# A change to a kernel

A Trainium2 kernel in raw Bass. Each change is traced through the code before it is run; then its result is given, and at the end why.

## The inputs

The reference program's inputs, by name, type and shape:

~~~text
L0_attn_x: float32 [1, 2048, 512]
L0_attn_ln1_g: float32 [512]
L0_attn_ln1_b: float32 [512]
L0_attn_ln2_g: float32 [512]
L0_attn_ln2_b: float32 [512]
L0_attn_tm_decay: float32 [512]
L0_attn_tm_first: float32 [512]
L0_attn_tm_mk: float32 [1, 1, 512]
L0_attn_tm_mv: float32 [1, 1, 512]
L0_attn_tm_mr: float32 [1, 1, 512]
L0_attn_Wk: float32 [512, 512]
L0_attn_Wv: float32 [512, 512]
L0_attn_Wr: float32 [512, 512]
L0_attn_Wo: float32 [512, 512]
L0_attn_cm_mk: float32 [1, 1, 512]
L0_attn_cm_mr: float32 [1, 1, 512]
L0_attn_Wkey: float32 [2048, 512]
L0_attn_Wval: float32 [512, 2048]
L0_attn_Wcr: float32 [512, 512]
L0_ffn_w_gate_up: float32 [4096, 512]
L0_ffn_w_down: float32 [512, 2048]
~~~

## The kernel

This version passes the check below. Parts that the changes do not touch are left out, as marked.

~~~python
from contextlib import ExitStack
import concourse.bass as bass
from concourse import mybir
ALU = mybir.AluOpType
ACT = mybir.ActivationFunctionType
F32 = mybir.dt.float32
F32R = mybir.dt.float32r
P = 128
H = 512
INNER = 2048
TOKENS = 2048
KT = H // P
BT = 512
BLOCKS = TOKENS // BT
SUBS = BT // P
EPS = 1e-5
# ... lines 17 to 32 left out
PAIRS = BLOCKS // 2
KEY_UNITS = INNER // (2 * P)
GATE_UNITS = INNER // P
KEYS = PAIRS * KEY_UNITS
UNITS = KEYS + PAIRS * GATE_UNITS
FIRST = (0, KEY_UNITS, KEYS, KEYS + GATE_UNITS)
# ... lines 39 to 45 stand in the diff
A11, A12, A22, S1, S2, S3, S4 = range(SEVEN)
B11, B21, B22, T4, T1, T2, T3 = range(SEVEN)
MADE_ORDER = (B11, T3, T2, B21, T1, T4, B22)
def stage_of(u):
    return max(n for n in range(STAGE_COUNT) if FIRST[n] <= u)
def stage_start(u):
    return u in FIRST
def is_key(u):
    return u < KEYS
def chunk_of(u):
# ... lines 56 to 67 stand in the diff
    g, b = divmod(h, 2)
# ... lines 69 to 77 stand in the diff
    x_blocks = x.rearrange("o (b s p) h -> (o b) p s h", p=P, s=SUBS)
    out_blocks = out.rearrange("o (b s p) h -> (o b) p s h", p=P, s=SUBS)
    with ExitStack() as ctx:
        def sb(name, shape, dt=F32):
            return ctx.enter_context(nc.sbuf_tensor(name, shape, dt))
        def sem(name):
            return ctx.enter_context(nc.semaphore(name))
        ident = sb("ident", [P, P])
# ... lines 86 to 88 left out
        moments = sb("moments", [P, SUBS, 6])
        stats1 = sb("stats1", [P, BLOCKS, SUBS, 2])
        stats2 = sb("stats2", [P, SUBS, 2])
        var_eps = sb("var_eps", [P, 2, SUBS])
        rstd1 = sb("rstd1", [P, BLOCKS, 2, SUBS])
        rstd2 = sb("rstd2", [P, SUBS])
        minus_half = sb("minus_half", [P, 2, SUBS])
        TILE = 4 * BT
        AT_OPERAND = 0
        AT_WEIGHTS = AT_OPERAND + BLOCKS * KT * 2 * TILE
        AT_FEAT = AT_WEIGHTS + 16 * 2 * TILE
        AT_RESID = AT_FEAT + 4 * KT * BLOCKS * (1 + BT)
# ... lines 101 to 106 left out
        def at(name, offset, shape, dt=F32):
            return nc.alloc_sbuf_tensor_at(name, shape, dt, offset=base + offset)
        operand = at("operand", AT_OPERAND, [P, BLOCKS, KT, 2, BT], F32R)
        weights = at("weights", AT_WEIGHTS, [P, 16, 2, 512], F32R)
        feat = at("feat", AT_FEAT, [P, KT, BLOCKS, 1 + BT])
        resid = at("resid", AT_RESID, [P, BLOCKS, SUBS, H])
        made = at("made", AT_MADE, [P, RING, BT])
        staging = at("staging", AT_STAGING, [P, STAGES, 512])
        e2 = at("e2", AT_E2, [P, BT])
        ROW = 2 * TILE
        LEFT = 2 * SEVEN * HALF * 4
        combo = at("combo", AT_OPERAND, [P, SEVEN, 2, 2, BT], F32R)
        raw = [at("raw0", AT_OPERAND + SEVEN * 4 * TILE, [P, KT, BT]),
               at("raw1", AT_WEIGHTS + 12 * ROW, [P, KT, BT])]
# ... lines 121 to 131 stand in the diff
        bank = [ctx.enter_context(nc.psum_tensor(f"bank{i}", [P, 512], F32)) for i in range(8)]
        A, B = bank[:4], bank[4:]
# ... lines 134 to 139 stand in the diff
            return early(item) if item < EARLY else staging[:, item % STAGES, :]
        def token_tile(b, s):
            return feat[:, s, b, 1:1 + BT]
        def place(kind, b, k, part):
            if kind == "cr" and b == BLOCKS - 1:
                return last_cr[:, k, part, :]
            if kind == "cr":
                return weights[:, (ROW_K, ROW_V)[b % 2] + k, part, :]
            return operand[:, slot_of(kind, b), k, part, :]
        def combined(c, k):
            return {B11: raw[0][:, k, :], T2: raw[0][:, k, :], B21: raw[0][:, k + 2, :], T4: raw[0][:, k + 2, :],
                    T1: raw[1][:, k, :], B22: raw[1][:, k + 2, :], T3: extra[:, k, :]}[c]
        def made_at(n):
            return made[:, n % RING, :]
# ... lines 154 to 159 left out
        x1_kept = [sem(f"x1_kept{b}") for b in range(BLOCKS)]
        gate_kept = [sem(f"gate_kept{b}") for b in range(BLOCKS)]
# ... lines 162 to 165 left out
        ln_moments, ln_stats, ln_var = sem("ln_moments"), sem("ln_stats"), sem("ln_var")
        ln_rstd, half_set = sem("ln_rstd"), sem("half_set")
# ... lines 168 to 174 left out
        g_e2, g_done = sem("g_e2"), sem("g_done")
        xn_ready, o_psum, x1_ready = sem("xn_ready"), sem("o_psum"), sem("x1_ready")
        z2_ready, t2_psum, h2_ready = sem("z2_ready"), sem("t2_psum"), sem("h2_ready")
# ... lines 178 to 183 stand in the diff
        p1, p2, p3, p4, p5, p6, p7 = (sem(f"product{n}") for n in range(1, 8))
        x_copied, seventh_copied = sem("x_copied"), sem("seventh_copied")
        z_seeded, v_summed = sem("z_seeded"), sem("v_summed")
        silu_done, gated = sem("silu_done"), sem("gated")
# ... lines 188 to 194 stand in the diff
        def silu_by(u, n):
            return (4 * u if is_key(u) else 4 * KEYS + 2 * (u - KEYS)) + n + 1
        KEY_TILES = ((0, 0), (0, 1), (1, 1), (1, 0))
        block = ctx.enter_context(nc.Block())
        @block.sync
        def _(sp):
            def load(item, source):
                if item >= EARLY + STAGES:
                    sp.wait_ge(item_done, item - STAGES + 1)
                sp.dma_start(staging[:, item % STAGES, :], source).then_inc(staged[item % STAGES], 16)
            def load_early(items):
                for item in items:
                    sp.dma_start(early(item), wts[item]).then_inc(early_loaded[item], 16)
            def load_x_again(b):
                sp.wait_ge(op_made, operand_at("v", b) + KT)
                sp.dma_start(feat[:, :, b, 1:1 + BT], x_blocks[b]).then_inc(x_again[b], 16)
            def keep_x1(b):
                sp.wait_ge(x_onto[b], 16)
                sp.dma_start(kept_x1[b], resid[:, b]).then_inc(x1_kept[b], 16)
            def keep_gate(b):
                sp.wait_ge(sr_ready, SUBS * (b + 1))
                sp.dma_start(kept_gate[b], feat[:, :, b % 2, 1:1 + BT]).then_inc(gate_kept[b], 16)
            def load_quart(u):
# ... lines 218 to 227 stand in the diff
                        sp.wait_ge(cr_psum, SUBS * BLOCKS)
                    else:
                        sp.wait_ge(right_lo, t - 1)
                    n = t % (2 * KEY_UNITS) if t < 2 * KEYS else 2 * KEY_UNITS + (t - 2 * KEYS) % GATE_UNITS
                    sp.dma_start(tall_staged[t % 2][:], tall[n]).then_inc(tall_loaded[t % 2], 16)
# ... lines 233 to 245 stand in the diff
            sp.dma_start(ident[:], identity).then_inc(ident_loaded, 16)
            load_early(range(ITEM_R, ITEM_K))
            sp.dma_start(resid[:, 1], x_blocks[1]).then_inc(x_loaded[0], 16)
            load_early(range(ITEM_K, ITEM_V))
            for b in range(2, BLOCKS):
                sp.dma_start(resid[:, b], x_blocks[b]).then_inc(x_loaded[b - 1], 16)
# ... lines 252 to 263 left out
            keep_gate(1)
            keep_x1(3)
            keep_gate(2)
# ... lines 267 to 289 stand in the diff
            def three_passes(acc, left, right, first, last):
                pe.matmul(acc, left(0), right(0), start=first, stop=False)
                pe.matmul(acc, left(0), right(1), start=False, stop=False)
                return pe.matmul(acc, left(1), right(0), start=False, stop=last)
            def product(acc, u, a, c, fresh):
                if stage_start(u):
                    pe.wait_ge(combo_lo, 2 * (SEVEN * stage_of(u) + MADE_ORDER.index(c) + 1))
                wts_of = left[u % 2]
                for k in range(2):
                    hi, lo = (wts_of[:, part, a, k * P:(k + 1) * P] for part in range(2))
                    pe.matmul(acc[:], hi, combo[:, c, k, 0, :], start=fresh and k == 0, stop=False, skip_group_check=True)
                    pe.matmul(acc[:], hi, combo[:, c, k, 1, :], start=False, stop=False, skip_group_check=True)
                    mm = pe.matmul(acc[:], lo, combo[:, c, k, 0, :], start=False, stop=k == 1, skip_group_check=True)
                return mm
            def features(kind, b, item, row, banks, done, bank_free, by_operand, between=None):
                def weight(j, k, part):
                    return weights[:, row + k, part, j * P:(j + 1) * P]
                if by_operand:
                    for k in range(KT):
# ... lines 309 to 316 left out
                        for j in range(KT):
                            mm = pe.matmul(banks[j][:], weight(j, k, 0), place(kind, b, k, 1), start=False,
# ... lines 319 to 323 left out
                else:
                    for j in range(KT):
                        bank_free(j)
                        for k in range(KT):
# ... lines 328 to 330 left out
                            mm = three_passes(banks[j][:], lambda p: weight(j, k, p),
                                              lambda p: place(kind, b, k, p), k == 0, k == KT - 1)
                        mm.then_inc(done, 1)
            def tokens(kind, b, item, row, done, bank_free):
                for s in range(SUBS):
                    bank_free(s)
                    for k in range(KT):
# ... lines 338 to 340 left out
                        mm = three_passes(B[s][:], lambda p: place(kind, b, k, p)[:, s * P:(s + 1) * P],
                                          lambda p: weights[:, row + k, p, :], k == 0, k == KT - 1)
                    mm.then_inc(done, 1)
            def transposes(source, banks, done, bank_free):
                for k in range(KT):
                    bank_free(k)
                    for s in range(SUBS):
                        mm = pe.transpose(banks[k][:, s * P:(s + 1) * P], source(s)[:, k * P:(k + 1) * P], ident[:])
                    mm.then_inc(done, 1)
            def first_norm1():
                for s in range(SUBS):
                    pe.wait_ge(z1_ready, s + 1)
                    for k in range(KT):
                        mm = pe.transpose(A[k][:, s * P:(s + 1) * P], resid[:, 0, s, k * P:(k + 1) * P], ident[:])
# ... lines 355 to 384 left out
            def norm2(b):
# ... lines 386 to 391 left out
                transposes(lambda s: token_tile(b, s), A, t2_psum, bank_free)
            def channel_receptance(b):
                def bank_free(s):
                    if b:
                        pe.wait_ge(sr_ready, SUBS * (b - 1) + s + 1)
# ... lines 397 to 405 stand in the diff
                after = [j for j in range(BLOCKS) if NORM3_AFTER[j] <= n < NORM3_AFTER[j] + SUBS]
                if after:
                    pe.wait_ge(t3_kept, SUBS * after[0] + s + 1)
                elif n >= SUBS:
                    pe.wait_ge(added, n - SUBS + 1)
# ... lines 411 to 417 stand in the diff
                for s in range(SUBS):
# ... lines 419 to 439 stand in the diff
                    pe.wait_ge(silu_done, silu_by(u - 1, 2))
                else:
                    pe.wait_ge(gated, 2 * (u - KEYS))
                product(V, u, S3, T3, True).then_inc(p7, 1)
                some(0)
                pe.wait_ge(x_copied, u + 1)
                product(Y, u, S2, T2, False).then_inc(p6, 1)
                product(X, u, A12, B21, False).then_inc(p2, 1)
                some(1)
                pe.wait_ge(z_seeded, u + 1)
                product(Y, u, S1, T1, False).then_inc(p5, 1)
# ... lines 451 to 453 left out
                product(Y, u, S4, B22, False).then_inc(p3, 1)
# ... lines 455 to 476 left out
            channel_receptance(1)
            norm2(3)
            channel_receptance(2)
# ... lines 480 to 488 stand in the diff
                act.wait_ge(staged[parity], 8 * (item - parity) + (16 - 8 * EARLY))
                act.activation(weights[:, row, 0, :], staging[:, parity, :], ACT.Copy).then_inc(w_hi, 1)
            def early_hi(item, row):
                for k in range(KT):
                    act.wait_ge(early_loaded[item + k], 16)
                    act.activation(weights[:, row + k, 0, :], early(item + k), ACT.Copy).then_inc(w_hi, 1)
# ... lines 495 to 497 left out
            def operand_hi(kind, b, k):
                n = operand_at(kind, b) + k
                act.wait_ge(op_made, n + 1)
                act.activation(place(kind, b, k, 0), made[:, n % RING, :], ACT.Copy).then_inc(op_hi, 1)
# ... lines 502 to 560 left out
            def rest_of_ck(b):
# ... lines 562 to 566 left out
                else:
                    act.wait_ge(combo_lo, 2 * SEVEN)
                for k in range(KT):
                    act.activation(raw[b % 2][:, k, :], feat[:, k, b, 0:BT], ACT.Copy,
                                   scale=rest[:, MIXES["ck"], k:k + 1]).then_inc(ck_rest, 1)
            def channel_receptance(b):
# ... lines 573 to 576 left out
                else:
                    act.wait_ge(gate_kept[b - 2], 16)
                for s in range(SUBS):
                    act.wait_ge(cr_psum, SUBS * b + s + 1)
# ... lines 581 to 594 stand in the diff
                    g, i = t // 2, t % 2
                    act.wait_ge(tall_loaded[i], 16 * (g + 1))
                    if g >= 2:
                        act.wait_ge(out_psum, 2 * SUBS * (g - 1))
                    else:
                        act.wait_ge(cr_psum, SUBS * BLOCKS)
                    act.activation(right[:, g % 2, i, 0, :], tall_staged[i][:], ACT.Copy).then_inc(right_hi, 1)
            def combo_hi_of(stage, c):
                if stage:
                    act.wait_ge(used[c], FIRST[stage])
                else:
                    act.wait_ge(o_psum, SUBS * BLOCKS)
                if c in (T1, T2, T3, T4):
                    act.wait_ge(t_made, 8 * stage + 2 * ((T3, T1, T2, T4).index(c) + 1))
                elif stage < 2:
                    act.wait_ge(ck_made, 2 * KT * (stage + 1))
                else:
                    act.wait_ge(t3_kept, 2 * SUBS * (stage - 1))
# ... lines 613 to 621 stand in the diff
                if u:
                    act.wait_ge(inner_lo, tile - RING + 1)
                else:
                    act.wait_ge(op_lo, OPERANDS)
                act.activation(made_at(tile), source[:], ACT.Silu).then_inc(silu_done, 1)
                if u == 0 and n == 0:
                    act.wait_ge(ck_made, KT * BLOCKS)
                    act.wait_ge(gate_kept[BLOCKS - 2], 16)
                    act.wait_ge(gate_kept[BLOCKS - 1], 16)
                act.wait_ge(silu_done, tile + 1)
                inner_hi_tile(tile, 2 * u + b, i)
            def gate_tile(u, b, source):
                tile = 4 * KEYS + 2 * (u - KEYS) + b
                act.wait_ge(inner_lo, tile - RING + 1)
                act.activation(made_at(tile), source[:], ACT.Silu).then_inc(silu_done, 1)
            def gated_hi(u):
                for b in range(2):
                    n = 2 * (u - KEYS) + b
# ... lines 640 to 648 stand in the diff
                after = stage_of(u + 1) if u + 1 < UNITS and stage_start(u + 1) else None
                act.wait_ge(p1, u + 1)
                if u:
                    act.wait_ge(silu_done, silu_by(u - 1, 3 if is_key(u - 1) else 1))
                else:
                    act.wait_ge(sr_ready, SUBS * BLOCKS)
                act.activation(Y[:], X[:], ACT.Copy).then_inc(x_copied, 1)
                if after is not None:
                    combo_hi_of(after, B11)
# ... lines 658 to 660 left out
                act.activation(seventh[:], V[:], ACT.Copy).then_inc(seventh_copied, 1)
                if u == 0:
                    rest_of_ck(2)
                if u > KEYS:
# ... lines 665 to 684 stand in the diff
                if is_key(u):
                    act.wait_ge(p4, u + 1)
# ... lines 687 to 689 left out
                act.wait_ge(p3, u + 1)
                if is_key(u):
# ... lines 692 to 694 left out
                if after is not None:
# ... lines 696 to 756 left out
        def _(dve):
# ... lines 758 to 784 left out
            def norm_stats(n, tile_of, stats, again=False):
                for s in range(SUBS):
                    dve.bn_stats(moments[:, s, :], tile_of(s)).then_inc(ln_moments, 1)
                for s in range(SUBS):
                    dve.wait_ge(ln_moments, SUBS * n + s + 1)
                    dve.bn_aggr(stats[:, s, :], moments[:, s, :]).then_inc(ln_stats, 1)
                dve.wait_ge(ln_stats, SUBS * (n + 1))
                if again:
                    var_of_both(stats[:, :, 1], slice(None), ln_var)
                else:
                    dve.tensor_scalar(var_eps[:, 0], stats[:, :, 1], EPS, None, ALU.add).then_inc(ln_var, 1)
# ... lines 796 to 861 left out
            def output(b, tiles=range(SUBS)):
                for s in tiles:
                    dve.wait_ge(o_psum, SUBS * b + s + 1)
                    dve.wait_ge(xn_ready, SUBS * b + s + 1)
                    dve.tensor_tensor(resid[:, b, s, :], B[s][:], resid[:, b, s, :], ALU.add).then_inc(x1_ready, 1)
# ... lines 867 to 869 left out
            def norm2(b):
                dve.wait_ge(ln_rstd, BLOCKS + b)
                for s in range(SUBS):
                    dve.tensor_scalar(token_tile(b, s), resid[:, b, s, :], stats2[:, s, 0:1], rstd2[:, s:s + 1],
                                      ALU.subtract, ALU.mult).then_inc(z2_ready, 1)
            def mix_cr(b):
                n = operand_at("cr", b)
                for k in range(KT):
                    dve.wait_ge(cr_rest, KT * b + k + 1)
                    tile = made[:, (n + k) % RING, :]
                    dve.scalar_tensor_tensor(out=tile, in0=feat[:, k, b, 1:1 + BT],
                                             scalar=vec[:, 5 + MIXES["cr"], k:k + 1], in1=tile,
                                             op0=ALU.mult, op1=ALU.add).then_inc(op_made, 1)
            def mix_ck(b):
                for k in range(KT):
                    dve.wait_ge(ck_rest, KT * b + k + 1)
                    tile = raw[b % 2][:, k, :]
                    dve.scalar_tensor_tensor(out=tile, in0=feat[:, k, b, 1:1 + BT],
# ... lines 888 to 899 stand in the diff
                    dve.wait_ge(item_done, ITEMS)
                if stage < 2:
                    dve.wait_ge(ck_made, 2 * KT * (stage + 1))
                else:
                    dve.wait_ge(t3_kept, 2 * SUBS * (stage - 1))
                for k in range(2):
                    dve.tensor_tensor(combined(T3, k), raw[1][:, k + 2, :], raw[1][:, k, :],
                                      ALU.subtract).then_inc(t_made, 1)
                for k in range(2):
                    dve.tensor_tensor(raw[1][:, k, :], raw[1][:, k, :], raw[0][:, k, :],
                                      ALU.subtract).then_inc(t_made, 1)
            def combo_lo_of(stage, c):
                for k in range(2):
                    dve.wait_ge(combo_hi, 2 * (SEVEN * stage + MADE_ORDER.index(c)) + k + 1)
                    dve.tensor_tensor(combo[:, c, k, 1, :], combined(c, k), combo[:, c, k, 0, :].bitcast(F32),
                                      ALU.subtract).then_inc(combo_lo, 1)
            def make_t2(stage):
                dve.wait_ge(combo_lo, 2 * (SEVEN * stage + MADE_ORDER.index(B11) + 1))
                dve.wait_ge(t_made, 8 * stage + 4)
                for k in range(2):
                    dve.tensor_tensor(raw[0][:, k, :], raw[1][:, k + 2, :], raw[1][:, k, :],
                                      ALU.subtract).then_inc(t_made, 1)
            def make_t4(stage):
                dve.wait_ge(combo_lo, 2 * (SEVEN * stage + MADE_ORDER.index(B21) + 1))
                dve.wait_ge(t_made, 8 * stage + 6)
# ... lines 925 to 932 stand in the diff
                    dve.wait_ge(x1_kept[b], 16)
# ... lines 934 to 955 stand in the diff
                if u == 0:
                    dve.wait_ge(sr_ready, SUBS * BLOCKS)
                elif is_key(u - 1):
                    dve.wait_ge(silu_done, silu_by(u - 1, 1))
                dve.tensor_tensor(Z[:], Y[:], seventh[:], ALU.add).then_inc(z_seeded, 1)
            def sum_v(u):
                dve.wait_ge(p5, u + 1)
                dve.tensor_tensor(V[:], Y[:], seventh[:], ALU.add).then_inc(v_summed, 1)
            def gate(u, b):
                n = 2 * (u - KEYS) + b
# ... lines 966 to 969 left out
                    dve.wait_ge(v_summed, u + 1)
                tile = made_at(4 * KEYS + n)
# ... lines 972 to 1021 stand in the diff
            first_norm1()
            constants()
# ... lines 1024 to 1073 left out
            right_sums(0)
            combo_lo_of(0, B11)
            make_t2(0)
            combo_lo_of(0, T3)
            edge(3, h2_ready)
            mix_cr(3)
            combo_lo_of(0, T2)
            combo_lo_of(0, B21)
            make_t4(0)
            combo_lo_of(0, T1)
            combo_lo_of(0, T4)
# ... lines 1085 to 1093 stand in the diff
                pool.tensor_tensor(weights[:, row, 1, :], raw, weights[:, row, 0, :].bitcast(F32),
                                   ALU.subtract).then_inc(item_done, 1)
            def matrix_lo(item, row, rows=range(KT)):
# ... lines 1097 to 1099 left out
            def x_added(b):
                pool.wait_ge(z2_ready, SUBS * (b + 1))
                pool.dma_start(resid[:, b], x_blocks[b], accum_op=ALU.add).then_inc(x_onto[b], 16)
            def operand_lo(kind, b, tiles=range(KT)):
                n = operand_at(kind, b)
                for k in tiles:
                    pool.wait_ge(op_hi, n + k + 1)
                    pool.tensor_tensor(place(kind, b, k, 1), made[:, (n + k) % RING, :],
                                       place(kind, b, k, 0).bitcast(F32), ALU.subtract).then_inc(op_lo, 1)
            def first_norm1():
                for s in range(SUBS):
                    pool.wait_ge(first_var, 2 * (s + 1))
                    pool.tensor_tensor(rstd1[:, 0, :, s], var_eps[:, :, s], minus_half[:, :, s],
                                       ALU.pow).then_inc(first_rstd, 1)
            def norm1(b):
                pool.wait_ge(ln_var, 2 * b)
                pool.tensor_tensor(rstd1[:, b], var_eps[:], minus_half[:], ALU.pow).then_inc(ln_rstd, 1)
            def norm(n):
# ... lines 1118 to 1127 stand in the diff
                    pool.wait_ge(right_hi, t + 1)
                    pool.tensor_tensor(right[:, g % 2, i, 1, :], tall_staged[i][:],
# ... lines 1130 to 1136 stand in the diff
                    inner_lo_tile(4 * KEYS + 2 * (u - KEYS) + b, 2 * chunk_of(u) + b, u % 2)
# ... lines 1138 to 1150 stand in the diff
                        inner_lo_tile(4 * u + n, 2 * u + KEY_TILES[n][0], KEY_TILES[n][1])
            pool.memset(minus_half[:], -0.5).then_inc(half_set, 1)
# ... lines 1153 to 1195 left out
def kernel(**inputs):
# ... lines 1197 to 1206 left out
    pieces = []
# ... lines 1208 to 1211 left out
    wide = [quarters(w_key[n * HALF:n * HALF + P], w_key[n * HALF + P:(n + 1) * HALF]) for n in range(KEY_UNITS)]
# ... lines 1213 to 1230 left out
~~~

## The check

Each version is built for the chip and then run in the instruction-level simulator with its race detector on. The run must end, and the outputs must be finite and agree with the reference within bounds. A version can fail by a data race, a semaphore race, a deadlock, NaN or inf, wrong values, a read of memory that it has not written, or a refusal by the build. The simulator fills memory that was never written with NaN and refuses most reads of bytes that still belong to an earlier tile.

## Change 1, to the kernel above

~~~diff
--- before.py
+++ after.py
@@ -39,7 +39,6 @@
 STAGE_COUNT = len(FIRST)
 CHUNKS = 2 * KEYS
 HALVES = 2 * CHUNKS
-TAIL = (HALVES - 2, HALVES - 1)
 SEVEN = 7
 HALF = 2 * P
 QUARTERS = 4
@@ -56,12 +55,18 @@
     return u if u < KEYS else KEYS + (u - KEYS) // 2
 def pair_of_chunk(g):
     return (g // KEY_UNITS) % 2 if g < KEYS else (g - KEYS) // KEY_UNITS
-def halves_in(u):
-    if u == 0:
-        return ()
+LAG = SUBS // 2
+def tiles_until(u):
     if u < KEYS:
-        return (2 * (u - 1), 2 * (u - 1) + 1)
-    return (u + KEYS - 2,)
+        return 2 * SUBS * u
+    return SUBS * (u + KEYS - 1) - LAG
+def tiles_in(u, slot):
+    first, last = (tiles_until(u - 1), tiles_until(u)) if u else (0, 0)
+    if u == KEYS:
+        return (first + slot // 2,) if slot % 2 == 0 else ()
+    share = (last - first) // 4
+    return tuple(range(first + share * slot, first + share * (slot + 1)))
+TILES = SUBS * HALVES
 def block_of_half(h):
     return 2 * pair_of_chunk(h // 2) + h % 2
 def inner_tiles_by(h):
@@ -69,9 +74,20 @@
     if g < KEYS:
         return 4 * g + 2 * b + 2
     return 4 * KEYS + 4 * (g - KEYS) + 2 + b + 1
-FIN_UNIT = (KEY_UNITS + 1, KEY_UNITS + 4, KEYS + 1, KEYS + 5)
-NORM3_UNIT = tuple(u + 2 for u in FIN_UNIT)
-NORM3_AFTER = tuple(SUBS * (halves_in(u)[-1] + 1) for u in NORM3_UNIT)
+FIN_UNIT = (KEY_UNITS + 1, KEY_UNITS + 3, KEYS + 3, KEYS + 7)
+NORM3_UNIT = tuple(u + 3 for u in FIN_UNIT)
+NORM3_AFTER = tuple(tiles_until(u) for u in NORM3_UNIT)
+SUMS_UNIT = (None, 4, KEYS - 1, FIRST[3] - 4)
+FRESH = tuple(u for u in range(UNITS) if stage_of(u) % 2 == 0)
+def is_fresh(u):
+    return stage_of(u) % 2 == 0
+def fresh_until(u):
+    return len([f for f in FRESH if f < u])
+def weights_of(u):
+    return u % KEY_UNITS if is_key(u) else KEY_UNITS + (u - KEYS) % GATE_UNITS
+def same_parity(us, u):
+    return len([f for f in us if f <= u and f % 2 == u % 2])
+CACHED = tuple(u for u in range(UNITS) if not is_fresh(u))
 VECTORS = ["ln1_g", "ln1_b", "ln2_g", "ln2_b", "tm_first", "tm_mr", "tm_mk", "tm_mv", "cm_mr", "cm_mk"]
 MIXES = {"r": 0, "k": 1, "v": 2, "cr": 3, "ck": 4}
 def build(nc, x, wts, wide, tall, vectors, identity, out):
@@ -121,11 +137,13 @@
         quart = at("quart", AT_WEIGHTS + 14 * ROW, [P, 2 * QUARTERS, HALF])
         left = [at("left0", AT_WEIGHTS + 8 * ROW, [P, 2, SEVEN, HALF], F32R),
                 at("left1", AT_WEIGHTS, [P, 2, SEVEN, HALF], F32R)]
+        left_back = [at("left_back0", AT_WEIGHTS + 8 * ROW, [P, 2, SEVEN, HALF]),
+                     at("left_back1", AT_WEIGHTS, [P, 2, SEVEN, HALF])]
         tall_staged = [at("tall_staged0", AT_WEIGHTS + 8 * ROW + LEFT, [P, H]),
                        at("tall_staged1", AT_WEIGHTS + LEFT, [P, H])]
         right = at("right", AT_WEIGHTS + 4 * ROW, [P, 2, 2, 2, H], F32R)
-        inner = at("inner", AT_FEAT, [P, 3, 2, 2, BT], F32R)
-        fin = at("fin", AT_FEAT + 12 * TILE, [P, SUBS, H])
+        inner = at("inner", AT_FEAT, [P, 4, 2, 2, BT], F32R)
+        fin = raw
         last_cr = at("last_cr", AT_RESID, [P, KT, 2, BT], F32R)
         extra = staging
         seventh = e2
@@ -134,6 +152,8 @@
         X, Y, V, Z = B
         kept = nc.dram_tensor("kept", (2, BLOCKS, P, SUBS, H), F32, kind="Internal").ap()
         kept_gate, kept_x1 = kept[0], kept[1]
+        kept_left = nc.dram_tensor("kept_left", (KEY_UNITS + GATE_UNITS, P, 2, SEVEN, HALF), F32,
+                                   kind="Internal").ap()
         def early(item):
             return feat[:, item % KT, 2 + item // KT, 1:1 + BT]
         def landing(item):
@@ -178,6 +198,8 @@
         cr_psum, sr_ready = sem("cr_psum"), sem("sr_ready")
         quart_loaded, sums_done = sem("quart_loaded"), sem("sums_done")
         left_hi, left_lo = sem("left_hi"), sem("left_lo")
+        left_kept = [sem(f"left_kept{n}") for n in range(2)]
+        left_loaded = [[sem(f"left_loaded{n}_{part}") for part in range(2)] for n in range(2)]
         tall_loaded = [sem(f"tall_loaded{n}") for n in range(2)]
         right_hi, right_lo = sem("right_hi"), sem("right_lo")
         t_made, combo_hi, combo_lo = sem("t_made"), sem("combo_hi"), sem("combo_lo")
@@ -188,7 +210,7 @@
         inner_hi, inner_lo = sem("inner_hi"), sem("inner_lo")
         out_psum, added = sem("out_psum"), sem("added")
         fin_loaded = [sem(f"fin_loaded{n}") for n in range(2)]
-        x2_gated, x2_made = sem("x2_gated"), sem("x2_made")
+        x2_gated, x2_made, x2_moments = sem("x2_gated"), sem("x2_made"), sem("x2_moments")
         z3_ready, t3_psum, t3_kept = sem("z3_ready"), sem("t3_psum"), sem("t3_kept")
         out_stored = sem("out_stored")
         used = {B11: p1, T3: p7, T2: p6, B21: p2, T1: p5, T4: p4, B22: p3}
@@ -218,10 +240,19 @@
                 if u == 0:
                     sp.wait_ge(o_psum, SUBS * BLOCKS)
                 else:
-                    sp.wait_ge(left_lo, 2 * u)
-                    sp.wait_ge(left_hi, 2 * u)
-                n = u % KEY_UNITS if is_key(u) else KEY_UNITS + (u - KEYS) % GATE_UNITS
-                sp.dma_start(quart[:, 0:QUARTERS, :], wide[n]).then_inc(quart_loaded, 16)
+                    sp.wait_ge(left_lo, 2 * fresh_until(u))
+                    sp.wait_ge(left_hi, 2 * fresh_until(u))
+                sp.dma_start(quart[:, 0:QUARTERS, :], wide[weights_of(u)]).then_inc(quart_loaded, 16)
+            def keep_left(u):
+                sp.wait_ge(left_lo, 2 * (fresh_until(u) + 1))
+                sp.dma_start(kept_left[weights_of(u)], left[u % 2][:].bitcast(F32)).then_inc(left_kept[u % 2], 16)
+            def load_left(u):
+                if u - 2 in FRESH:
+                    sp.wait_ge(left_kept[u % 2], 16 * same_parity(FRESH, u))
+                sp.wait_ge(p3, u - 1)
+                for part, a in ((0, slice(0, 3)), (1, slice(3, SEVEN))):
+                    sp.dma_start(left_back[u % 2][:, :, a, :],
+                                 kept_left[weights_of(u)][:, :, a, :]).then_inc(left_loaded[u % 2][part], 16)
             def load_tall(u):
                 for t in (2 * u, 2 * u + 1) if is_key(u) else (KEYS + u,):
                     if t < 2:
@@ -233,13 +264,10 @@
             def load_fin(j, s):
                 if s >= 2:
                     sp.wait_ge(x2_made, SUBS * j + s - 1)
-                elif j:
-                    sp.wait_ge(t3_psum, SUBS * j)
-                else:
-                    sp.wait_ge(x1_kept[0], 16)
-                    sp.wait_ge(gate_kept[BLOCKS - 1], 16)
-                sp.dma_start(fin[:, 2 * (s % 2), :], kept_gate[j][:, s, :]).then_inc(fin_loaded[s % 2], 16)
-                sp.dma_start(fin[:, 2 * (s % 2) + 1, :], kept_x1[j][:, s, :]).then_inc(fin_loaded[s % 2], 16)
+                else:
+                    sp.wait_ge(combo_lo, 2 * SEVEN * (2 + j // 2))
+                sp.dma_start(fin[j % 2][:, 2 * (s % 2), :], kept_gate[j][:, s, :]).then_inc(fin_loaded[s % 2], 16)
+                sp.dma_start(fin[j % 2][:, 2 * (s % 2) + 1, :], kept_x1[j][:, s, :]).then_inc(fin_loaded[s % 2], 16)
             for n in range(SUBS):
                 sp.dma_start(resid[:, 0, n], x_blocks[0][:, n, :]).then_inc(x_first[n], 16)
             sp.dma_start(vec[:], vectors).then_inc(vec_loaded, 16)
@@ -267,23 +295,31 @@
             load_quart(1)
             keep_gate(3)
             load_tall(0)
+            keep_left(0)
             for u in range(1, UNITS):
                 load_tall(u)
-                if u + 1 < UNITS:
+                if u + 1 in FRESH:
                     load_quart(u + 1)
+                if u + 1 in CACHED:
+                    load_left(u + 1)
+                if u in FRESH:
+                    keep_left(u)
                 for j in range(BLOCKS):
+                    if u == FIN_UNIT[j] - 1:
+                        load_fin(j, 0)
+                        load_fin(j, 1)
                     if u == FIN_UNIT[j]:
-                        for s in range(SUBS):
-                            load_fin(j, s)
+                        load_fin(j, 2)
+                        load_fin(j, 3)
                 if u == FIRST[3] + 4:
                     for b in range(2):
                         sp.wait_ge(added, SUBS * (2 * (KEYS + KEY_UNITS)))
                         sp.dma_start(out_blocks[b], resid[:, b]).then_inc(out_stored, 16)
-            for h in TAIL:
-                for s in range(SUBS):
-                    sp.wait_ge(added, SUBS * h + s + 1)
-                    sp.dma_start(out_blocks[block_of_half(h)][:, s, :],
-                                 resid[:, block_of_half(h), s]).then_inc(out_stored, 16)
+            for n in range(TILES - 2 * SUBS, TILES):
+                h, s = divmod(n, SUBS)
+                sp.wait_ge(added, n + 1)
+                sp.dma_start(out_blocks[block_of_half(h)][:, s, :],
+                             resid[:, block_of_half(h), s]).then_inc(out_stored, 16)
             sp.wait_ge(out_stored, 16 * (2 + 2 * SUBS))
         @block.tensor
         def _(pe):
@@ -397,9 +433,9 @@
                     else:
                         pe.wait_ge(x1_ready, SUBS * (BLOCKS - 1) + s + 1)
                 tokens("cr", b, ITEM_CR, ROW_CR, cr_psum, bank_free)
-            def out_half(h, s):
+            def out_tile(n):
+                h, s = divmod(n, SUBS)
                 g = h // 2
-                n = SUBS * h + s
                 if s == 0:
                     pe.wait_ge(inner_lo, inner_tiles_by(h))
                     pe.wait_ge(right_lo, 2 * g + 2)
@@ -411,7 +447,7 @@
                 else:
                     pe.wait_ge(h2_ready, KT * BLOCKS)
                 for i in range(2):
-                    mm = three_passes(A[s][:], lambda p: inner[:, h % 3, i, p, s * P:(s + 1) * P],
+                    mm = three_passes(A[s][:], lambda p: inner[:, h % 4, i, p, s * P:(s + 1) * P],
                                       lambda p: right[:, g % 2, i, p, :], i == 0, i == 1)
                 mm.then_inc(out_psum, 1)
             def norm3(j):
@@ -419,21 +455,24 @@
                     pe.wait_ge(z3_ready, SUBS * j + s + 1)
                     pe.wait_ge(added, NORM3_AFTER[j] - SUBS + s + 1)
                     for k in range(KT):
-                        mm = pe.transpose(A[s][:, k * P:(k + 1) * P], fin[:, s, k * P:(k + 1) * P], ident[:])
+                        mm = pe.transpose(A[s][:, k * P:(k + 1) * P], fin[j % 2][:, s, k * P:(k + 1) * P], ident[:])
                     mm.then_inc(t3_psum, 1)
             def unit(u):
-                pieces = [(h, s) for h in halves_in(u) for s in range(SUBS)]
-                share = len(pieces) // 4
-                def some(n):
-                    for h, s in pieces[share * n:share * (n + 1)]:
-                        out_half(h, s)
-                pe.wait_ge(left_lo, 2 * u + 1)
+                def some(slot):
+                    for n in tiles_in(u, slot):
+                        out_tile(n)
+                def left_there(part):
+                    if u in FRESH:
+                        pe.wait_ge(left_lo, 2 * fresh_until(u) + part + 1)
+                    else:
+                        pe.wait_ge(left_loaded[u % 2][part], 16 * same_parity(CACHED, u))
+                left_there(0)
                 if u:
                     pe.wait_ge(silu_done, silu_by(u - 1, 0))
                 else:
                     pe.wait_ge(sr_ready, SUBS * (BLOCKS - 1) + 1)
                 product(X, u, A11, B11, True).then_inc(p1, 1)
-                pe.wait_ge(left_lo, 2 * u + 2)
+                left_there(1)
                 if u == 0:
                     pe.wait_ge(sr_ready, SUBS * (BLOCKS - 1) + 3)
                 elif is_key(u - 1):
@@ -480,9 +519,8 @@
             channel_receptance(3)
             for u in range(UNITS):
                 unit(u)
-            for h in TAIL:
-                for s in range(SUBS):
-                    out_half(h, s)
+            for n in range(tiles_until(UNITS - 1), TILES):
+                out_tile(n)
         @block.scalar
         def _(act):
             def weight_hi(item, row, parity):
@@ -581,14 +619,16 @@
                     act.activation(token_tile(b % 2, s), B[s][:], ACT.Sigmoid).then_inc(sr_ready, 1)
             def unit_left_hi(u, part):
                 if part == 0:
-                    act.wait_ge(quart_loaded, 16 * (u + 1))
+                    act.wait_ge(quart_loaded, 16 * (fresh_until(u) + 1))
                     if u >= 2:
                         act.wait_ge(p3, u - 1)
                     else:
                         act.wait_ge(cr_psum, SUBS * (BLOCKS if u else 2))
+                    if u - 2 in FRESH:
+                        act.wait_ge(left_kept[u % 2], 16 * same_parity(FRESH, u - 2))
                     act.activation(left[u % 2][:, 0, 0:3, :], quart[:, 1:4, :], ACT.Copy).then_inc(left_hi, 1)
                 else:
-                    act.wait_ge(sums_done, 4 * (u + 1))
+                    act.wait_ge(sums_done, 4 * (fresh_until(u) + 1))
                     act.activation(left[u % 2][:, 0, 3:7, :], quart[:, 4:8, :], ACT.Copy).then_inc(left_hi, 1)
             def unit_right_hi(u):
                 for t in (2 * u, 2 * u + 1) if is_key(u) else (KEYS + u,):
@@ -613,9 +653,9 @@
                 for k in range(2):
                     act.activation(combo[:, c, k, 0, :], combined(c, k), ACT.Copy).then_inc(combo_hi, 1)
             def inner_hi_tile(n, h, i):
-                if h >= 3:
-                    act.wait_ge(out_psum, SUBS * (h - 2))
-                act.activation(inner[:, h % 3, i, 0, :], made_at(n), ACT.Copy).then_inc(inner_hi, 1)
+                if h >= 4:
+                    act.wait_ge(out_psum, SUBS * (h - 3))
+                act.activation(inner[:, h % 4, i, 0, :], made_at(n), ACT.Copy).then_inc(inner_hi, 1)
             def key_tile(u, n, source):
                 tile = 4 * u + n
                 b, i = KEY_TILES[n]
@@ -640,9 +680,8 @@
                     act.wait_ge(gated, n + 1)
                     inner_hi_tile(4 * KEYS + n, 2 * chunk_of(u) + b, u % 2)
             def norm3(j):
-                act.wait_ge(combo_lo, 2 * SEVEN * (2 + j // 2))
+                act.wait_ge(t3_psum, SUBS * (j + 1))
                 for s in range(SUBS):
-                    act.wait_ge(t3_psum, SUBS * j + s + 1)
                     act.activation(raw[j % 2][:, :, s * P:(s + 1) * P], A[s][:].rearrange("p (k t) -> p k t", k=KT),
                                    ACT.Copy).then_inc(t3_kept, 1)
             def unit(u):
@@ -665,20 +704,22 @@
                     gated_hi(u - 1)
                 if after is not None:
                     combo_hi_of(after, T3)
-                if u + 1 < UNITS:
+                if u + 1 in FRESH:
                     unit_left_hi(u + 1, 0)
-                unit_right_hi(u)
+                if is_key(u):
+                    unit_right_hi(u)
                 if after is not None:
                     combo_hi_of(after, T2)
                 if u == 0:
                     rest_of_ck(3)
-                if u + 1 < UNITS:
+                if u + 1 in FRESH:
                     unit_left_hi(u + 1, 1)
                 act.wait_ge(p2, u + 1)
                 if is_key(u):
                     key_tile(u, 0, X)
                 else:
                     gate_tile(u, 0, X)
+                    unit_right_hi(u)
                 if after is not None:
                     combo_hi_of(after, B21)
                     combo_hi_of(after, T1)
@@ -888,12 +929,13 @@
                                              scalar=vec[:, 5 + MIXES["ck"], k:k + 1], in1=tile,
                                              op0=ALU.mult, op1=ALU.add).then_inc(ck_made, 1)
             def sums(u):
-                dve.wait_ge(quart_loaded, 16 * (u + 1))
+                done = 4 * fresh_until(u)
+                dve.wait_ge(quart_loaded, 16 * (fresh_until(u) + 1))
                 dve.tensor_tensor(quart[:, 4, :], quart[:, 0, :], quart[:, 3, :], ALU.add).then_inc(sums_done, 1)
                 dve.tensor_tensor(quart[:, 6, :], quart[:, 1, :], quart[:, 0, :], ALU.subtract).then_inc(sums_done, 1)
-                dve.wait_ge(sums_done, 4 * u + 1)
+                dve.wait_ge(sums_done, done + 1)
                 dve.tensor_tensor(quart[:, 5, :], quart[:, 4, :], quart[:, 1, :], ALU.subtract).then_inc(sums_done, 1)
-                dve.wait_ge(sums_done, 4 * u + 3)
+                dve.wait_ge(sums_done, done + 3)
                 dve.tensor_tensor(quart[:, 7, :], quart[:, 2, :], quart[:, 5, :], ALU.subtract).then_inc(sums_done, 1)
             def right_sums(stage):
                 if stage == 0:
@@ -925,8 +967,9 @@
                 for k in range(2):
                     dve.tensor_tensor(raw[0][:, k + 2, :], raw[0][:, k + 2, :], raw[0][:, k, :],
                                       ALU.subtract).then_inc(t_made, 1)
-            def accumulate(h, s):
-                n, b = SUBS * h + s, block_of_half(h)
+            def accumulate(n):
+                h, s = divmod(n, SUBS)
+                b = block_of_half(h)
                 dve.wait_ge(out_psum, n + 1)
                 tile = resid[:, b, s, :]
                 if h // 2 in FIRST[:2]:
@@ -934,22 +977,39 @@
                     dve.tensor_copy(tile, A[s][:]).then_inc(added, 1)
                 else:
                     dve.tensor_tensor(tile, A[s][:], tile, ALU.add).then_inc(added, 1)
-            def make_x2(j, tiles):
-                for s in tiles:
-                    tile = resid[:, j, s, :]
-                    dve.wait_ge(fin_loaded[s % 2], 32 * (2 * j + s // 2 + 1))
-                    dve.wait_ge(added, SUBS * (2 * KEY_UNITS * (j // 2 + 1) - 2 + j % 2) + s + 1)
-                    dve.tensor_tensor(tile, tile, fin[:, 2 * (s % 2), :], ALU.mult).then_inc(x2_gated, 1)
-                    dve.wait_ge(x2_gated, SUBS * j + s + 1)
-                    dve.tensor_tensor(tile, tile, fin[:, 2 * (s % 2) + 1, :], ALU.add).then_inc(x2_made, 1)
-            def norm3_stats(j):
+            def make_x2(j, s):
+                tile = resid[:, j, s, :]
+                dve.wait_ge(fin_loaded[s % 2], 32 * (2 * j + s // 2 + 1))
+                dve.wait_ge(added, SUBS * (2 * KEY_UNITS * (j // 2 + 1) - 2 + j % 2) + s + 1)
+                dve.tensor_tensor(tile, tile, fin[j % 2][:, 2 * (s % 2), :], ALU.mult).then_inc(x2_gated, 1)
+                dve.wait_ge(x2_gated, SUBS * j + s + 1)
+                dve.tensor_tensor(tile, tile, fin[j % 2][:, 2 * (s % 2) + 1, :], ALU.add).then_inc(x2_made, 1)
+            def x2_sums(j, s):
+                dve.wait_ge(x2_made, SUBS * j + s + 1)
+                dve.bn_stats(moments[:, s, :], resid[:, j, s, :]).then_inc(x2_moments, 1)
+            def x2_stats(j):
+                for s in range(SUBS):
+                    dve.wait_ge(x2_moments, SUBS * j + s + 1)
+                    dve.bn_aggr(stats2[:, s, :], moments[:, s, :]).then_inc(ln_stats, 1)
+                dve.wait_ge(ln_stats, SUBS * (2 * BLOCKS + j + 1))
+                dve.tensor_scalar(var_eps[:, 0], stats2[:, :, 1], EPS, None, ALU.add).then_inc(ln_var, 1)
+            def norm3(j, s):
+                dve.wait_ge(ln_rstd, 2 * BLOCKS + j)
                 dve.wait_ge(x2_made, SUBS * (j + 1))
-                norm_stats(2 * BLOCKS + j, lambda s: resid[:, j, s, :], stats2)
-            def norm3(j):
-                dve.wait_ge(ln_rstd, 2 * BLOCKS + j)
-                for s in range(SUBS):
-                    dve.tensor_scalar(fin[:, s, :], resid[:, j, s, :], stats2[:, s, 0:1], rstd2[:, s:s + 1],
-                                      ALU.subtract, ALU.mult).then_inc(z3_ready, 1)
+                dve.tensor_scalar(fin[j % 2][:, s, :], resid[:, j, s, :], stats2[:, s, 0:1], rstd2[:, s:s + 1],
+                                  ALU.subtract, ALU.mult).then_inc(z3_ready, 1)
+            def last_norm(u, slot):
+                for j in range(BLOCKS):
+                    piece = 2 * (u - FIN_UNIT[j]) + slot
+                    if 0 <= piece < SUBS:
+                        make_x2(j, piece)
+                    if 0 < piece <= SUBS:
+                        x2_sums(j, piece - 1)
+                    if piece == SUBS:
+                        x2_stats(j)
+                    if SUBS < piece <= SUBS + 2:
+                        norm3(j, 2 * (piece - SUBS - 1))
+                        norm3(j, 2 * (piece - SUBS - 1) + 1)
             def seed(u):
                 dve.wait_ge(p6, u + 1)
                 dve.wait_ge(seventh_copied, u + 1)
@@ -972,50 +1032,43 @@
                 dve.tensor_tensor(tile, (Z, V)[b][:], tile, ALU.mult).then_inc(gated, 1)
             def unit(u):
                 after = stage_of(u + 1) if u + 1 < UNITS and stage_start(u + 1) else None
-                pieces = [(h, s) for h in halves_in(u) for s in range(SUBS)]
-                share = len(pieces) // 4
-                def some(n):
-                    for h, s in pieces[share * n:share * (n + 1)]:
-                        accumulate(h, s)
-                if after is not None:
-                    right_sums(after)
+                def some(slot):
+                    for n in tiles_in(u, slot):
+                        accumulate(n)
                 some(0)
+                if u == SUMS_UNIT[2]:
+                    right_sums(2)
                 if after is not None:
                     combo_lo_of(after, B11)
-                    make_t2(after)
                 seed(u)
                 if u == 0:
                     mix_ck(2)
-                if u + 1 < UNITS:
+                if u + 1 in FRESH:
                     sums(u + 1)
                 if after is not None:
-                    combo_lo_of(after, T3)
-                for j in range(BLOCKS):
-                    if u == FIN_UNIT[j]:
-                        make_x2(j, (0, 1))
-                    if u == FIN_UNIT[j] + 1:
-                        norm3_stats(j)
+                    make_t2(after)
+                last_norm(u, 0)
                 some(1)
                 if after is not None:
-                    combo_lo_of(after, T2)
+                    combo_lo_of(after, T3)
                 sum_v(u)
                 if u == 0:
                     mix_ck(3)
+                for stage in (1, 3):
+                    if u == SUMS_UNIT[stage]:
+                        right_sums(stage)
                 some(2)
-                for j in range(BLOCKS):
-                    if u == FIN_UNIT[j]:
-                        make_x2(j, (2, 3))
-                    if u == FIN_UNIT[j] + 1:
-                        norm3(j)
+                last_norm(u, 1)
                 if after is not None:
+                    combo_lo_of(after, T2)
                     combo_lo_of(after, B21)
                     make_t4(after)
-                    combo_lo_of(after, T1)
                 if not is_key(u):
                     gate(u, 0)
                     gate(u, 1)
                 some(3)
                 if after is not None:
+                    combo_lo_of(after, T1)
                     combo_lo_of(after, T4)
                     combo_lo_of(after, B22)
             first_token()
@@ -1085,9 +1138,8 @@
             combo_lo_of(0, B22)
             for u in range(UNITS):
                 unit(u)
-            for h in TAIL:
-                for s in range(SUBS):
-                    accumulate(h, s)
+            for n in range(tiles_until(UNITS - 1), TILES):
+                accumulate(n)
         @block.gpsimd
         def _(pool):
             def weight_lo(row, raw):
@@ -1118,10 +1170,12 @@
                 pool.wait_ge(ln_var, BLOCKS + n - 1)
                 pool.tensor_tensor(rstd2[:], var_eps[:, 0], minus_half[:, 0], ALU.pow).then_inc(ln_rstd, 1)
             def unit_left_lo(u, part):
-                pool.wait_ge(left_hi, 2 * u + part + 1)
-                a, q = ((slice(0, 3), slice(1, 4)), (slice(3, 7), slice(4, 8)))[part]
-                pool.tensor_tensor(left[u % 2][:, 1, a, :], quart[:, q, :], left[u % 2][:, 0, a, :].bitcast(F32),
-                                   ALU.subtract).then_inc(left_lo, 1)
+                pool.wait_ge(left_hi, 2 * fresh_until(u) + part + 1)
+                for a in ((0, 1), (2,)) if part == 0 else ((3, 4), (5, 6)):
+                    n = len(a)
+                    lo = pool.tensor_tensor(left[u % 2][:, 1, a[0]:a[0] + n, :], quart[:, a[0] + 1:a[0] + 1 + n, :],
+                                            left[u % 2][:, 0, a[0]:a[0] + n, :].bitcast(F32), ALU.subtract)
+                lo.then_inc(left_lo, 1)
             def unit_right_lo(u):
                 for t in (2 * u, 2 * u + 1) if is_key(u) else (KEYS + u,):
                     g, i = t // 2, t % 2
@@ -1130,7 +1184,7 @@
                                        right[:, g % 2, i, 0, :].bitcast(F32), ALU.subtract).then_inc(right_lo, 1)
             def inner_lo_tile(n, h, i):
                 pool.wait_ge(inner_hi, n + 1)
-                pool.tensor_tensor(inner[:, h % 3, i, 1, :], made_at(n), inner[:, h % 3, i, 0, :].bitcast(F32),
+                pool.tensor_tensor(inner[:, h % 4, i, 1, :], made_at(n), inner[:, h % 4, i, 0, :].bitcast(F32),
                                    ALU.subtract).then_inc(inner_lo, 1)
             def gated_lo(u):
                 for b in range(2):
@@ -1138,13 +1192,16 @@
             def unit(u):
                 if u > KEYS:
                     gated_lo(u - 1)
-                if u + 1 < UNITS:
+                if u + 1 in FRESH:
                     unit_left_lo(u + 1, 0)
-                unit_right_lo(u)
-                if u + 1 < UNITS:
+                if is_key(u):
+                    unit_right_lo(u)
+                if u + 1 in FRESH:
                     unit_left_lo(u + 1, 1)
+                if not is_key(u):
+                    unit_right_lo(u)
                 for j in range(BLOCKS):
-                    if u == FIN_UNIT[j] + 1:
+                    if u == FIN_UNIT[j] + 2:
                         norm(2 * BLOCKS + j)
                 if is_key(u):
                     for n in range(4):
~~~

### Trace

1. The hunks in order.
   - Constants: `TAIL` and `halves_in` go. `LAG`, `tiles_until`, `tiles_in`, `TILES`, new `FIN_UNIT`/`NORM3_UNIT`/`NORM3_AFTER`, `SUMS_UNIT`, `FRESH` and `CACHED` arrive.
   - Buffers: `left_back` aliases `left`, `inner` has 4 slots, `fin = raw`, and DRAM `kept_left` is new.
   - Semaphores: `left_kept`, `left_loaded` and `x2_moments` are new.
   - sp: `keep_left`, `load_left`, new waits in `load_fin`, which now runs over two loop trips; stores go by tile.
   - pe: `out_tile`, `norm3` reads `fin[j % 2]`, `left_there`.
   - act: new counts in `unit_left_hi`, `inner_hi_tile` modulo 4, `norm3` waits once, `unit_right_hi` moves in gate units.
   - dve: `sums` counts, `accumulate(n)`, `last_norm`, moved `right_sums`, `make_t2` and combos.
   - pool: `unit_left_lo` is split, `unit_right_lo` moves, `norm` runs at `FIN_UNIT + 2`.

2. Numbers: KEY_UNITS 8, GATE_UNITS 16, KEYS 16, UNITS 48, FIRST (0, 8, 16, 32), TILES 256. `tiles_until` gives 0, 8, ..., 120 for u=15, then 122 at 16, 126 at 17 and 246 at 47. Unit 1 has tiles 0..7. Unit 16 has 120 in slot 0 and 121 in slot 2. Unit 17 has 122..125, and the tail has 246..255. Every tile occurs once, on pe and dve alike.

3. Does four-slot `inner` fit and stay ordered? 16 tiles of 2048 bytes are 32768, and `feat` has 4*16*513 = 32832. Slot 3 is first written for h=3, after `act.wait_ge(ck_made, KT * BLOCKS)` and both `gate_kept` waits in unit 0. For h=33, written in act's unit 17, `out_psum` must reach 120, and tile 119 is in unit 15. For h=35 it needs 128, and tile 127 is in unit 18. No cycle appears.

4. Are the saved weights ordered? `keep_left(0)` waits for `left_lo` 2. `unit_left_hi(2, 0)` waits `left_kept[0]` 16, so the read ends before the overwrite. `load_left(8)` waits `left_kept[0]` 16*4 (units 0, 2, 4, 6) and `p3` 7. `load_left(9)` waits `left_kept[1]` 64, and `keep_left(7)` was issued one trip earlier. At u=32 the count is 4+8=12. `load_left(10)` reads row 2, covered by the sp wait already met at 8. For `left_loaded`, unit u-2 waited before its `p3`, so only one load per semaphore is in flight. This place holds.

5. Can unit 16 wait on a count that does not come? `fresh_until(16)` is 8: `quart_loaded` 16*9 and `left_lo` 2*8+part+1. `load_quart(16)` is issued in trip 15. The counts agree. Splitting `unit_left_lo` puts the increment on the second instruction, and the first writes other entries. Whether the completion of the second covers the first rests on the Pool queue. The GPSIMD page says each core processes instructions in order, and completion needs all eight cores, so each core has finished the first one.

6. Do moved sums break `raw` or `extra`? `right_sums(1)` at u=4 follows all stage 0 combos on dve and waits `ck_made` 16. `t_made` becomes 12, while T3 asks for 10, T1 for 12 and `make_t2` for 12. `right_sums(2)` at 15 waits `t3_kept` 8, from norm3(1) of unit 14. `load_fin(0, 0)` waits `combo_lo` 28, when stage 1's last read of `raw` is done; for j=2 it waits 42, reached in unit 15. act's `norm3` waits for all four transposes before overwriting the `fin` bytes. These hold.

7. Is `fin_loaded` still unambiguous now that one block's loads may follow another's at once? The four loads of j=0 are sp trip 8: (0,0), (0,1); trip 9: (0,2) after `x2_made` 1, (0,3) after `x2_made` 2. With FIN_UNIT[1]=11, trip 10 issues (1,0) and (1,1). Their only wait is `combo_lo` 28, already met; the removed line was `sp.wait_ge(t3_psum, SUBS * j)`.
   dve takes pieces by `2 * (u - FIN_UNIT[j]) + slot`: `make_x2(0, 0)` and `(0, 1)` in unit 9, `(0, 2)` and `(0, 3)` in unit 10. `make_x2(0, 2)` waits `fin_loaded[0]` 32*(0+1+1)=64.

8. Does something else in trip 10 order (1,0) behind that wait? `load_tall(10)` waits `right_lo` 19 and 20, which are unit 9's. `load_left(11)` waits `p3` 10, which is the end of pe's unit 9. `keep_left` does not run at 10. `x2_made` has been asked for 2 only. Nothing depends on (0,2) having landed or on dve having passed 64. So the +32 of (0,2) and the +32 of (1,0) are both open on `fin_loaded[0]`, and the wait for 64 can be met by parts of either. The DMA page says exactly this of two DMAs in flight on one semaphore, and that completion on an issuing engine's queue is not FIFO. The same holds for `fin_loaded[1]` with (0,3) and (1,1). This is a semaphore race in unit 10.

9. Do the banks of the last norm stay ordered? `NORM3_AFTER` is 96, 112, 146, 162. The first two are multiples of 4. For j=2, unit 22 has tiles 142..145, with s = 2, 3, 0, 1. pe's `norm3(2)` waits `added` 146-4+s+1: 143 for s=0 and 144 for s=1. Bank A[0] last held tile 144, which needs 145, and A[1] held tile 145, which needs 146.
   `z3_ready` 9 and 10 come from dve's unit 21 and do not help. The wait for 146 at s=3 places norm3 after tile 145, so the transposes into A[1] are unordered with `accumulate(145)`. The call's own line is left out. That is a second fault, a data race on PSUM, twelve units later.

10. Remaining places. `stats2` for j=1 is rewritten in unit 13, after norm3(0) ended in unit 12. Pool's `norm(8)` waits `ln_var` 11, made in dve's unit 11 slot 0. In gate unit 18, act's right tile waits `out_psum` 128, and pe reaches tile 127 without needing it. Final stores are 2+8, matching `out_stored`.

11. Weighing: two faults stand. The open increments on `fin_loaded` are met in unit 10, whatever the timing, since no wait separates them. The misaligned `added` counts are met in unit 22. The forecast is that the race detector stops first on the semaphore, with a data race on bank A[0]/A[1] as the next candidate.

Verdict before the run: it fails with a semaphore race (chance of passing: 5 in 100).

### Result

The version read memory that it had not written, or went out of bounds.

~~~text
RuntimeError: Attempt to read data for sbuf tensor left0_60 (id: 29) accessed memory that's potentially conflicting with
  - left_back0_62 (line 124, 
~~~

## Trying a fix

The message, cut after "line 124,", refuses a read through `left0` because its bytes conflict with `left_back0`. Both lists use the same addresses. `load_left` writes `left_back[u % 2]`, but `product` reads `left[u % 2]`, so unit 8, the first cached unit, likely meets it first; odd units have the same slip with `left1`. The added `left_back` alias set it off. A repair can keep one tensor for writing and reading while the sp DMA stays F32 to F32; a destination `left[...].bitcast(F32)` supplies that at the single writer. The run stopped before the trace's other two faults could show, and both stand in the code: steps 7 and 8, `fin_loaded` lacks a wait on `x2_made`; step 9, `norm3` waits for the wrong `added` count at 146 and 162. Both are mended too.

~~~diff
--- before.py
+++ after.py
@@ -138,6 +138,4 @@
         left = [at("left0", AT_WEIGHTS + 8 * ROW, [P, 2, SEVEN, HALF], F32R),
                 at("left1", AT_WEIGHTS, [P, 2, SEVEN, HALF], F32R)]
-        left_back = [at("left_back0", AT_WEIGHTS + 8 * ROW, [P, 2, SEVEN, HALF]),
-                     at("left_back1", AT_WEIGHTS, [P, 2, SEVEN, HALF])]
         tall_staged = [at("tall_staged0", AT_WEIGHTS + 8 * ROW + LEFT, [P, H]),
                        at("tall_staged1", AT_WEIGHTS + LEFT, [P, H])]
@@ -252,5 +250,5 @@
                 sp.wait_ge(p3, u - 1)
                 for part, a in ((0, slice(0, 3)), (1, slice(3, SEVEN))):
-                    sp.dma_start(left_back[u % 2][:, :, a, :],
+                    sp.dma_start(left[u % 2][:, :, a, :].bitcast(F32),
                                  kept_left[weights_of(u)][:, :, a, :]).then_inc(left_loaded[u % 2][part], 16)
             def load_tall(u):
@@ -267,4 +265,6 @@
                 else:
                     sp.wait_ge(combo_lo, 2 * SEVEN * (2 + j // 2))
+                    if j:
+                        sp.wait_ge(x2_made, SUBS * j)
                 sp.dma_start(fin[j % 2][:, 2 * (s % 2), :], kept_gate[j][:, s, :]).then_inc(fin_loaded[s % 2], 16)
                 sp.dma_start(fin[j % 2][:, 2 * (s % 2) + 1, :], kept_x1[j][:, s, :]).then_inc(fin_loaded[s % 2], 16)
@@ -454,5 +454,5 @@
                 for s in range(SUBS):
                     pe.wait_ge(z3_ready, SUBS * j + s + 1)
-                    pe.wait_ge(added, NORM3_AFTER[j] - SUBS + s + 1)
+                    pe.wait_ge(added, NORM3_AFTER[j])
                     for k in range(KT):
                         mm = pe.transpose(A[s][:, k * P:(k + 1) * P], fin[j % 2][:, s, k * P:(k + 1) * P], ident[:])
~~~

The reload and the matmuls now name the same tensor, and every wait around the reload stays. In trip 10 sp waits for `x2_made` 4, which dve reaches in unit 10 with loads already issued, so no cycle appears. `norm3` already needed the full `added` count at s=3. The main risk is a build refusal of an F32 DMA feeding an F32R matmul; a further hidden race is the next. A pass is somewhat likelier than not. Chance of passing: 62 in 100.

The patched version passed the check.

The run confirms that one name for the `left` bytes and an F32 view are accepted (not run on a chip). For the reload the bytes moved stay the same. Neither the `x2_made` wait nor the `added` wait was tested alone. Both order more than needed: block 1's first load, (1,0), needs `x2_made` 3, not 4, and `norm3(0)` needs 93 at s=0, not 96. The count could be `NORM3_AFTER[j] - SUBS + (s - NORM3_AFTER[j]) % SUBS + 1`.

## Why change 1 failed

The deciding rule is in the statement of the check: most reads of bytes that still belong to an earlier tile are refused, whatever semaphore orders them. Before the change, the scalar engine and Pool wrote `left` under that name before each read. The Trainium skill's page "DMA: Bandwidth & Descriptors" says that a float32r destination always casts, which needs GpSimd; the F32 view avoids the cast. For the chip the address, layout and bytes were already right: only the checker objects to this fault.

The trace in hindsight. Step 4 went wrong. It checked the order and counts of `load_left(8)` and ended with "This place holds", without asking under which name the bytes were written and read. Step 1 had already recorded that "`left_back` aliases `left`". The line `left_back[u % 2]` beside `wts_of = left[u % 2]`, with the stated check, showed the refusal at unit 8. The message as cut names no unit; unit 8 follows from the code, as the first to read `left[0]` after `load_left` has written `left_back[0]`.

Step 11 therefore ranked wrongly: unit 8 comes before the `fin_loaded` overlap of unit 10 and before the bank fault of unit 22.

Those two findings recount correctly, though no run reported either. The tensor engine's call of `norm3` is on a left-out line, so its place after the unit's tiles is inferred from `NORM3_AFTER` and from the wait at s=3. The patched version closes both. The wait for `SUBS * j` on `x2_made` puts the next block's increments after the vector engine's last wait on `fin_loaded` for the block before. The wait for `NORM3_AFTER[j]` on `added` covers the last tile in every bank.

To carry over. When a change adds a second tensor name over bytes that another tensor also names, check that each reader uses the name under which the bytes were last written, besides checking the semaphores. If the alias avoids a casting DMA, check whether a view of the first name in the source's type avoids it too, or which engine may issue the cast.
